# PSUM bank for the mixing transposes in the last steps of the pair pipeline, and the wait that protects bank 0

A Trainium2 kernel in raw Bass, reviewed for correctness before it was run.

## The reference

~~~python
import numpy as np
import jax
import jax.numpy as jnp
def _softmax(x, axis=-1):
    return jax.nn.softmax(x, axis=axis)
def _gelu(x):
    return jax.nn.gelu(x, approximate=True)
def _silu(x):
    return jax.nn.silu(x)
def _sigmoid(x):
    return jax.nn.sigmoid(x)
def _layernorm(x, axis=-1, eps=1e-05):
    m = jnp.mean(x, axis=axis, keepdims=True)
    v = jnp.var(x, axis=axis, keepdims=True)
    return (x - m) / jnp.sqrt(v + eps)
def _scatter_add(tgt, idx, src, axis=0):
    return tgt.at[idx].add(src)
def _segment_sum(src, seg, n):
    return jax.ops.segment_sum(src, seg, n)
kernel_name = 'mk_xattn_ffn_d1_seqx_r4_0a30d2'
def setup_inputs(seed: int=0):
    np.random.seed(seed)
    _w = jnp.asarray
    def _rec_inputs():
        import jax
        import jax.numpy as jnp
        _rk = jax.random.key(seed)
        x = -0.0003929 + 0.9999 * jax.random.normal(jax.random.fold_in(_rk, 1), (128, 128, 256), jnp.float32)
        _lenS = 128 - jax.random.randint(jax.random.fold_in(_rk, 7), (128,), 0, max(1, 128 // 4) + 1, jnp.int32)
        _lenS2 = 128 - jax.random.randint(jax.random.fold_in(_rk, 8), (128,), 0, max(1, 128 // 4) + 1, jnp.int32)
        _ctx_1024P = jax.random.normal(jax.random.fold_in(_rk, 11), (128, 16, 256), jnp.float32)
        _ctx_1024c = jax.random.dirichlet(jax.random.fold_in(_rk, 511), 0.3 * jnp.ones((16,), jnp.float32), (128, 128))
        _ctx_1024t = jnp.einsum('bsk,bkd->bsd', _ctx_1024c, _ctx_1024P)
        _ctx_1024t = _ctx_1024t * jax.lax.rsqrt(jnp.mean(jnp.square(_ctx_1024t)) + 1e-12) * 0.953939
        ctx_1024 = 2.81802e-05 + 1.00001 * (_ctx_1024t + 0.3 * jax.random.normal(jax.random.fold_in(_rk, 611), (128, 128, 256), jnp.float32))
        return (x, ctx_1024)
    x, ctx_1024 = _rec_inputs()
    def _L0_xattn_setup():
        import jax, jax.numpy as jnp
        import numpy as np
        import math
        D_MODEL = 256
        N_HEADS = 16
        C = 1
        B, L = (8, 512)
        def _glorot(key, fan):
            lim = np.sqrt(6.0 / (fan + fan)).astype(np.float32)
            return jax.random.uniform(key, (fan, fan), jnp.float32, -lim, lim)
        key = jax.random.key(seed)
        ks = jax.random.split(key, 7)
        queries = jax.random.normal(ks[0], (B, L, D_MODEL), jnp.float32)
        keys = jax.random.normal(ks[1], (B, L, D_MODEL), jnp.float32)
        values = jax.random.normal(ks[2], (B, L, D_MODEL), jnp.float32)
        wq = _glorot(ks[3], D_MODEL)
        wk = _glorot(ks[4], D_MODEL)
        wv = _glorot(ks[5], D_MODEL)
        wo = _glorot(ks[6], D_MODEL)
        return {'queries': queries, 'keys': keys, 'values': values, 'wq': wq, 'wk': wk, 'wv': wv, 'wo': wo}
    _L0_xattn_all = _L0_xattn_setup()
    _L0_xattn_in = {k: v for k, v in _L0_xattn_all.items() if k in ('wq', 'wk', 'wv', 'wo')}
    del _L0_xattn_all
    def _L0_ffn_setup():
        import jax, jax.numpy as jnp
        import numpy as np
        def _ste(w, w_q):
            return w + jax.lax.stop_gradient(w_q - w)
        def quantize_w8_per(w, axis):
            amax = jnp.clip(jnp.max(jnp.abs(w), axis=axis, keepdims=True), 1e-08, None)
            scale = 127.0 / amax
            w_q = jnp.clip(jnp.round(w * scale), -128.0, 127.0) / scale
            return _ste(w, w_q)
        def quantize_a16(x):
            amax = jnp.clip(jnp.max(jnp.abs(x)), 1e-08, None)
            scale = 32767.0 / amax
            x_q = jnp.clip(jnp.round(x * scale), -32768.0, 32767.0) / scale
            return _ste(x, x_q)
        key = jax.random.key(seed)
        k1, k2, k3 = jax.random.split(key, 3)
        d_model, d_ff = (256, 1024)
        x = jax.random.normal(k1, (4, 512, d_model), dtype=jnp.float32)
        W_in = jax.random.normal(k2, (d_model, d_ff), dtype=jnp.float32) / np.sqrt(d_model)
        b_in = jnp.zeros((d_ff,), dtype=jnp.float32)
        W_out = jax.random.normal(k3, (d_ff, d_model), dtype=jnp.float32) / np.sqrt(d_ff)
        b_out = jnp.zeros((d_model,), dtype=jnp.float32)
        return {'x': x, 'W_in': W_in, 'b_in': b_in, 'W_out': W_out, 'b_out': b_out}
    _L0_ffn_all = _L0_ffn_setup()
    _L0_ffn_in = {k: v for k, v in _L0_ffn_all.items() if k in ('W_in', 'b_in', 'W_out', 'b_out')}
    del _L0_ffn_all
    return {'x': x, 'ctx_1024': ctx_1024, 'L0_xattn_wq': _L0_xattn_in['wq'], 'L0_xattn_wk': _L0_xattn_in['wk'], 'L0_xattn_wv': _L0_xattn_in['wv'], 'L0_xattn_wo': _L0_xattn_in['wo'], 'L0_ffn_W_in': _L0_ffn_in['W_in'], 'L0_ffn_b_in': _L0_ffn_in['b_in'], 'L0_ffn_W_out': _L0_ffn_in['W_out'], 'L0_ffn_b_out': _L0_ffn_in['b_out']}
def reference(x, ctx_1024, L0_xattn_wq, L0_xattn_wk, L0_xattn_wv, L0_xattn_wo, L0_ffn_W_in, L0_ffn_b_in, L0_ffn_W_out, L0_ffn_b_out):
    import jax
    import jax.numpy as jnp
    def _L0_xattn_ref(queries, keys, values, wq, wk, wv, wo):
        import jax, jax.numpy as jnp
        import numpy as np
        import math
        D_MODEL = 256
        N_HEADS = 16
        C = 1
        B, L = (8, 512)
        def _glorot(key, fan):
            lim = np.sqrt(6.0 / (fan + fan)).astype(np.float32)
            return jax.random.uniform(key, (fan, fan), jnp.float32, -lim, lim)
        Bv, Lv, _ = queries.shape
        H = N_HEADS
        Dh = D_MODEL // N_HEADS
        Q = (queries @ wq).reshape(Bv, Lv, H, Dh).transpose(0, 2, 3, 1)
        K = (keys @ wk).reshape(Bv, Lv, H, Dh).transpose(0, 2, 3, 1)
        V = (values @ wv).reshape(Bv, Lv, H, Dh).transpose(0, 2, 3, 1)
        corr = jnp.fft.irfft(jnp.fft.rfft(Q, axis=-1) * jnp.conj(jnp.fft.rfft(K, axis=-1)), n=Lv, axis=-1)
        k_top = int(math.floor(C * math.log(Lv)))
        top_vals, top_idx = jax.lax.top_k(corr, k_top)
        w = jax.nn.softmax(top_vals, axis=-1)
        t = jnp.arange(Dh)
        out = jnp.zeros_like(V)
        for i in range(k_top):
            gather_idx = (t[None, None, :] - top_idx[..., i]) % Dh
            rolled = jnp.take_along_axis(V, gather_idx[..., None], axis=2)
            out = out + w[..., i, None] * rolled
        out = out.transpose(0, 2, 1, 3).reshape(Bv, Lv, D_MODEL)
        return out @ wo
    def _L0_ffn_ref(x, W_in, b_in, W_out, b_out):
        import jax, jax.numpy as jnp
        import numpy as np
        def _ste(w, w_q):
            return w + jax.lax.stop_gradient(w_q - w)
        def quantize_w8_per(w, axis):
            amax = jnp.clip(jnp.max(jnp.abs(w), axis=axis, keepdims=True), 1e-08, None)
            scale = 127.0 / amax
            w_q = jnp.clip(jnp.round(w * scale), -128.0, 127.0) / scale
            return _ste(w, w_q)
        def quantize_a16(x):
            amax = jnp.clip(jnp.max(jnp.abs(x)), 1e-08, None)
            scale = 32767.0 / amax
            x_q = jnp.clip(jnp.round(x * scale), -32768.0, 32767.0) / scale
            return _ste(x, x_q)
        W_in_sim = quantize_w8_per(W_in, axis=0)
        W_out_sim = quantize_w8_per(W_out, axis=1)
        x_sim = quantize_a16(x)
        hidden = jax.nn.gelu(x_sim @ W_in_sim + b_in, approximate=False)
        hidden_sim = quantize_a16(hidden)
        out = hidden_sim @ W_out_sim + b_out
        return out
    x = x + _L0_xattn_ref(_layernorm(x, axis=-1), ctx_1024, ctx_1024, L0_xattn_wq, L0_xattn_wk, L0_xattn_wv, L0_xattn_wo)
    x = x + _L0_ffn_ref(_layernorm(x, axis=-1), L0_ffn_W_in, L0_ffn_b_in, L0_ffn_W_out, L0_ffn_b_out)
    return x
_drawn_inputs = setup_inputs
def setup_inputs(seed=0):
    import zlib
    import numpy as np
    out = dict(_drawn_inputs(seed))
    spreads = {'L0_ffn_b_in': (0.0, 0.1), 'L0_ffn_b_out': (0.0, 0.1)}
    factors = {}
    for name, (base, spread) in spreads.items():
        noise = np.random.default_rng([zlib.crc32(name.encode()), seed]).standard_normal(out[name].shape)
        drawn = base * np.exp(spread * noise) if base else spread * noise
        out[name] = jnp.asarray(drawn.astype(out[name].dtype))
    for name, factor in factors.items():
        out[name] = (out[name] * factor).astype(out[name].dtype)
    return out
~~~

## The kernel before

This version passed the check below.

Parts that the change does not touch are left out, as marked.

~~~python
from contextlib import ExitStack
import concourse.bass as bass
from concourse import mybir
ALU = mybir.AluOpType
ACT = mybir.ActivationFunctionType
F32 = mybir.dt.float32
F16 = mybir.dt.float16
I16 = mybir.dt.int16
I32 = mybir.dt.int32
U32 = mybir.dt.uint32
AX_X = mybir.AxisListType.X
AX_XY = mybir.AxisListType.XY
RMAX = bass.bass_isa.ReduceOp.max
P = 128
HD = 16
NH = P // HD
NF = P // 2
KTOP = 4
UNROLL = 8
PEELED = 8
LAST = 5
INT16 = 32767.0
INT8 = 127.0
TINY = 1e-8
EPS = 1e-5
SAVED = 4
FINISH_AT = 4
OUT_AFTER = (5, 6, 7, 7)
C_DFT = 0
C_INV = C_DFT + P
C_ID = C_INV
C_MASK = C_ID + P
C_IOTA = C_MASK + P
C_LOW = C_IOTA + HD
C_KEEP = C_LOW + 1
C_ALL = C_KEEP + 3
W_UP = 64.0
Q_DOWN = 2.0 ** -22
G_UP = P / 2.0
CORR_UP = W_UP * W_UP * Q_DOWN * G_UP
def constants():
# ... lines 42 to 67 left out
    table[:, C_KEEP + 2] = (1 - keep) * Q_DOWN
    return table.astype(np.float32), inv16
def xattn_ffn_kernel(nc, x, ctx_in, ctx_turned, wq, wk, wv, wo, w_in, b_in, w_out, b_out, table, inv_table, out, x1_dram, h_dram):
    B, L, D = x.shape
    FF = w_in.shape[0]
    DC = D // P
    FC = FF // P
    PAIRS = B // 2
    QUADS = B // 4
    assert L == P and DC == 2 and (PAIRS - PEELED) % UNROLL == 0 and QUADS % 2 == 0
    x_v = x.rearrange("(n b) l d -> n l b d", b=2)
    c_v = ctx_in.rearrange("(n b) l d -> n l b d", b=2)
# ... lines 80 to 82 left out
    with ExitStack() as ctx:
        def sb(name, shape, dt):
            return ctx.enter_context(nc.sbuf_tensor(name, shape, dt))
        def sem(name):
            return ctx.enter_context(nc.semaphore(name))
        cst = sb("cst", [P, C_ALL], F32)
        dft = cst[:, C_DFT:C_DFT + P]
        ident = cst[:, C_ID:C_ID + P]
        mask = cst[:, C_MASK:C_MASK + P]
        low = cst[:, C_LOW:C_LOW + 1]
# ... lines 93 to 98 left out
        wout16 = sb("wout16", [P, FC, D], F16)
        xnt = sb("xnt", [P, PAIRS, DC, 2, P], F32)
        xq = xnt[:, :, :, :, :].bitcast(F16).rearrange("p n c b l -> p (n c b l)").rearrange(
            "p (q s c t) -> p q s c t", q=QUADS, s=2, c=DC)
        b_in_sb = sb("b_in_sb", [P, FC], F32)
        b_out_sb = sb("b_out_sb", [P, D], F32)
        xmax = sb("xmax", [P, PAIRS], F32)
        hmax = sb("hmax", [P, QUADS, FC], F32)
        win_max = sb("win_max", [P, FC], F32)
# ... lines 108 to 115 left out
        ARENA = 14700
        arena = sb("arena", [P, ARENA], F32)
        at = [0]
        def cut(n, words, shape):
            a = at[0]
            at[0] += n * words
            assert at[0] <= ARENA
            return [arena[:, a + k * words:a + (k + 1) * words].rearrange(shape[0], **shape[1]) for k in range(n)]
        PAIR = ("p (b d) -> p b d", dict(b=2))
        FOUR = ("p (c b l) -> p c b l", dict(c=2, b=2))
# ... lines 126 to 131 left out
        HALVES = ("p (s k) -> p s k", dict(s=2))
# ... lines 133 to 139 left out
        vt = cut(2, 512, FOUR)
        mt = cut(1, 512, FOUR)[0]
        ot16 = cut(1, 512, HALVES)[0].bitcast(F16).rearrange("p s (c b l) -> p s c b l", c=2, b=2)
        SMALL = ("p (g k) -> p g k", dict(g=4))
# ... lines 144 to 153 left out
        wmix = cut(1, 64, ("p (g r) -> p g r", dict(g=4)))[0]
        wrep = cut(1, 512, ("p (g r h) -> p g r h", dict(g=4, r=HD)))[0]
        st1 = cut(1, 12, PAIR)[0]
        st2 = cut(1, 12, PAIR)[0]
# ... lines 158 to 160 left out
        rs2 = cut(2, 2, ("p (b d) -> p b d", dict(b=2)))
        nm1 = cut(2, 2, ("p (b d) -> p b d", dict(b=2)))
        nm2 = cut(2, 2, ("p (b d) -> p b d", dict(b=2)))
        half = cut(1, 2, ("p (b d) -> p b d", dict(b=2)))[0]
        raw = xnt[:, :, :, :, :].rearrange("p n c b l -> p (n c b l)")[:, PAIRS * 512 - 10240:PAIRS * 512]
        w_in_raw = raw[:, 0:2048].rearrange("p (c d) -> p c d", c=FC)
        w_out_raw = raw[:, 2048:4096].rearrange("p (c n) -> p c n", c=FC)
        w_in_i = raw[:, 4096:5120].bitcast(I16).rearrange("p (c d) -> p c d", c=FC)
        w_out_i = raw[:, 5120:6144].bitcast(I16).rearrange("p (c d) -> p c d", c=FC)
        w_in_qt = raw[:, 6144:8192].rearrange("p (c d) -> p c d", c=FC)
        w_attn_raw = raw[:, 8192:10240].rearrange("p (w c n) -> p w c n", w=4, c=DC)
        at = [0]
        hidden_in = cut(1, SAVED * 512, ("p (f t) -> p f t", dict(f=SAVED)))[0]
        xi = hidden_in[:, 0, :].bitcast(I16).rearrange("p (c n t) -> p c n t", c=2, n=2)
        hid = cut(2, 512, ("p (k) -> p k", {}))
        hq = [v.bitcast(I16) for v in cut(4, 256, ("p (k) -> p k", {}))]
        halls = cut(2, FC * 512, ("p (f t) -> p f t", dict(f=FC)))
        gbuf = [v.rearrange("p f t -> p (f t)").bitcast(F16).rearrange("p (s f t) -> p s f t", s=2, f=FC) for v in halls]
        yq = cut(1, 2048, ("p (m b d) -> p m b d", dict(m=2, b=4)))[0]
        bank = [ctx.enter_context(nc.psum_tensor(f"bank{n}", [P, 512], F32)) for n in range(8)]
        four = lambda n: bank[n][:, :].rearrange("p (c b l) -> p c b l", c=2, b=2)
        freq = lambda n: bank[n][:, :].rearrange("p (c r b f) -> p c r b f", c=2, r=2, b=2)
        pair = lambda n: bank[n][:, :].rearrange("p (b d) -> p b d", b=2)
        names = """const_in direct_in weights_in w_in_loaded ffn_in w_in_rounded w_in_back w_in_ready
            half_ready p1 p2 rstd1 rstd2 ln1 ln1_stats ln2_stats front_cf front_fx
            cf_out fx_out v_done k_done q_done vt_out q_out q_patched terms_done sums_done inv_done
            sc_top hd_done top_done shift_done exp_done w16_done wrep_done mt_done mt_out ot_done
            ot_out ot_low fx_low cf_low sum_high cs_ready ct_high ct_ready w_high w_split y_done x1_done xn1_done xnt_done xnt_out xmax_part x_chain w_chain ln_chain
            wo_chain sc_chain xmax_all xmax_done x_scale wtop_all xi_done xhi_done xlo_done b_mm
            b_gelu b_max hmax_part hmax_all h_scale c_mm c_gelu c_hq c_hi c_lo c_y c_x1b
            c_out""".split()
        S = {n: sem("s_" + n) for n in names}
        s_x_in = [sem(f"s_x_in{n}") for n in range(UNROLL)]
        s_t_in = sem("s_t_in")
        s_c_in = [sem(f"s_c_in{n}") for n in range(2)]
        s_x1_st = sem("s_x1_st")
        s_x1_ld = [sem(f"s_x1_ld{n}") for n in range(2)]
        s_h_st = [sem(f"s_h_st{n}") for n in range(2)]
        s_h_ld = sem("s_h_ld")
        s_out = [sem(f"s_out{n}") for n in range(2)]
        def wait(eng, s, n):
            if isinstance(n, int) and n <= 0:
                return
            eng.wait_ge(s, n)
        def upto(n):
            return min(n, PAIRS) if isinstance(n, int) else n
        s_passed = sem("s_passed")
        def wait_apart(eng, s, n):
            eng.wait_ge(s, n)
            if not isinstance(n, int):
                eng.sem_inc(s_passed, 1)
        def steps(eng, step, last=LAST):
            for t in range(PEELED):
                step(t, t % UNROLL)
            with eng.Fori(PEELED // UNROLL, PAIRS // UNROLL) as j:
                for k in range(UNROLL):
                    step(j * UNROLL + k, k)
            for t in range(PAIRS, PAIRS + last):
                step(t, t % UNROLL)
        def active(t, lagged):
            if isinstance(t, int):
                return 0 <= t - lagged < PAIRS
            return True
        def landed(t, n):
            return 16 * (t // 2 + 1) if isinstance(t, int) else (t - n % 2) * 8 + 16
        NEW = FC - SAVED
        block = ctx.enter_context(nc.Block())
        @block.sync
        def _(sp):
            sp.dma_start(w_in_raw, w_in.rearrange("(c p) d -> p c d", p=P)).then_inc(S["w_in_loaded"], 16)
            sp.dma_start(cst[:, :], table).then_inc(S["const_in"], 16)
            def rows(v, p):
                if isinstance(p, int):
                    return v[p]
                names = "abcde"[:len(v.shape) - 1]
                return v[(bass.ds(p, 1),) + (slice(None),) * (len(v.shape) - 1)].rearrange(
                    f"n {' '.join(names)} -> (n {names[0]}) {' '.join(names[1:])}")
            def load_x(t, n):
                wait(sp, S["x1_done"], t - (UNROLL - 1))
                sp.dma_start(xin[n], rows(x_v, t)).then_inc(s_x_in[n], 16)
            def load_context(t, n):
                wait(sp, S["front_cf"], t - 1)
                sp.dma_start(cin[n % 2], rows(c_v, t)).then_inc(s_c_in[n % 2], 16)
            def load_turned(p):
                wait(sp, S["ct_ready"], p)
                sp.dma_start(cturn, rows(ctx_turned, p)).then_inc(s_t_in, 16)
            load_x(0, 0)
            for n, w in enumerate((wq, wv, wo, wk)):
                sp.dma_start(w_attn_raw[:, n, :, :], w.rearrange("(c p) n -> p c n", p=P)).then_inc(S["weights_in"], 16)
            load_context(0, 0)
            sp.dma_start(w_out_raw, w_out.rearrange("(c p) n -> p c n", p=P)).then_inc(S["ffn_in"], 16)
            sp.dma_start(inv16[:, :, :, :], inv_table).then_inc(S["direct_in"], 16)
            load_x(1, 1)
            load_context(1, 1)
            sp.dma_start(b_in_sb[:, :], b_in.rearrange("(c p) -> p c", p=P), allow_slow_non_contiguous=True).then_inc(S["ffn_in"], 16)
            sp.dma_start(b_out_sb[:, :], b_out.rearrange("(a n) -> a n", a=1).broadcast_to([P, D])).then_inc(S["ffn_in"], 16)
            def step(t, n):
                if active(t, 0) and not (isinstance(t, int) and t < 2):
                    load_x(t, n)
                if active(t, 1) and not (isinstance(t, int) and t < 3):
                    load_context(t - 1, n - 1)
                if active(t, LAST + 1):
                    p = t - (LAST + 1)
                    wait(sp, S["x1_done"], p + 1)
                    sp.dma_start(rows(x1_v, p), x1).then_inc(s_x1_st, 16)
                if active(t, 2):
                    load_turned(t - 2)
            steps(sp, step, LAST + 1)
            sp.wait_ge(s_x1_st, 16 * PAIRS)
            def store_hidden(q, m):
                sp.wait_ge(S["b_gelu"], q * FC + (FC + SAVED))
                sp.dma_start(rows(h_dram, q), halls[m][:, 0:SAVED, :].rearrange("p f t -> p (f t)")).then_inc(s_h_st[m], 16)
            with sp.Fori(0, QUADS // 2) as i:
                for m in range(2):
                    store_hidden(i * 2 + m, m)
            sp.wait_ge(s_h_st[0], 16 * (QUADS // 2))
            def load_hidden(q):
                wait(sp, S["c_hq"], (q - 1) * FC + SAVED)
                sp.dma_start(hidden_in.rearrange("p f t -> p (f t)"), rows(h_dram, q)).then_inc(s_h_ld, 16)
            def load_x1(q, m):
                wait(sp, s_out[m], 16 * ((q - m) // 2) if isinstance(q, int) else (q - m) * 8)
                sp.dma_start(yq[:, m, :, :], rows(x1_q, q)).then_inc(s_x1_ld[m], 16)
            def store(q, m):
# ... lines 284 to 298 left out
            for m in range(2):
                sp.wait_ge(s_out[m], 16 * (QUADS // 2))
        @block.tensor
        def _(pe):
            pe.wait_ge(S["const_in"], 16)
            pe.wait_ge(S["w_in_rounded"], 1)
            for f in range(FC):
                for c in range(DC):
                    last = nc.tensor.transpose(bank[f][:, c * P:(c + 1) * P], w_in_qt[:, f, c * P:(c + 1) * P], ident)
                last.then_inc(S["w_in_back"], 1)
            pe.wait_ge(S["direct_in"], 16)
            pe.wait_ge(S["w_split"], 1)
            pe.wait_ge(S["w_in_ready"], 2)
            PARTS = ((0, 0), (1, 0), (0, 1))
            def dft_context(p, n):
                m = n % 2
                wait(pe, s_c_in[m], landed(p, n))
                wait(pe, S["cf_low"], p)
                for c in range(DC):
                    for b in range(2):
                        last = nc.tensor.matmul(freq(1)[:, c, :, b, :], cin[m][:, b, c * P:(c + 1) * P], dft, start=True, stop=True)
                last.then_inc(S["front_cf"], 1)
            def dft_norm(p, n):
                m = n % 2
                wait(pe, S["ln1"], p + 1)
                wait(pe, S["fx_low"], p)
                for c in range(DC):
                    for b in range(2):
                        last = nc.tensor.matmul(freq(2)[:, c, :, b, :], xn[:, b, c * P:(c + 1) * P], dft, start=True, stop=True)
                last.then_inc(S["front_fx"], 1)
            def project_k(p):
                wait(pe, S["cf_low"], p + 1)
                wait(pe, S["terms_done"], p)
                for r in range(2):
                    for c in range(DC):
                        for n, (i, j) in enumerate(PARTS):
                            last = nc.tensor.matmul(bank[3][:, r * D:(r + 1) * D], cf16[:, i, c, r, :], w16[:, j, 3, c, :],
                                                    start=c == 0 and n == 0, stop=c == DC - 1 and n == 2)
                last.then_inc(S["k_done"], 1)
            def project_q(p):
                wait(pe, S["fx_low"], p + 1)
                wait(pe, S["q_patched"], p)
                for r in range(2):
                    for c in range(DC):
                        for n, (i, j) in enumerate(PARTS):
                            last = nc.tensor.matmul(bank[4][:, r * D:(r + 1) * D], fx16[:, i, c, r, :], w16[:, j, 0, c, :],
                                                    start=c == 0 and n == 0, stop=c == DC - 1 and n == 2)
                last.then_inc(S["q_done"], 1)
            def project_v(p, n):
                wait(pe, S["ct_ready"], p + 1)
                wait(pe, S["vt_out"], p)
                for e in range(DC):
                    for c in range(DC):
                        for k, (i, j) in enumerate(PARTS):
                            last = nc.tensor.matmul(bank[6][:, e * D:(e + 1) * D], w16[:, j, 1, c, e * P:(e + 1) * P],
                                                    ct16[:, i, c, :], start=c == 0 and k == 0, stop=c == DC - 1 and k == 2)
                last.then_inc(S["v_done"], 1)
            def mixing(p):
                wait(pe, S["wrep_done"], p + 1)
                wait(pe, S["x1_done"], p)
                for c in range(DC):
                    for b in range(2):
                        last = nc.tensor.transpose(four(0)[:, c, b, :], wrep[:, 2 * c + b, :, :].rearrange("p r h -> p (r h)"), ident)
                last.then_inc(S["mt_done"], 1)
            def turn_ln2(p, n):
                wait(pe, S["xn1_done"], p + 1)
                wait(pe, S["ot_out"], upto(p + 2))
                for c in range(DC):
                    for b in range(2):
                        last = nc.tensor.transpose(four(7)[:, c, b, :], xn1[:, b, c * P:(c + 1) * P], ident)
                last.then_inc(S["xnt_done"], 1)
            def attend(p, n):
                wait(pe, S["mt_out"], p + 1)
                wait(pe, S["vt_out"], p + 1)
                wait(pe, S["xnt_out"], p - 1)
                for c in range(DC):
                    for b in range(2):
                        last = nc.tensor.matmul(four(7)[:, c, b, :], vt[n % 2][:, c, b, :], mt[:, c, b, :], start=True, stop=True)
                last.then_inc(S["ot_done"], 1)
            def project_out(p):
                wait(pe, S["ot_low"], p + 1)
                wait(pe, S["mt_out"], p + 1)
                for b in range(2):
                    for c in range(DC):
                        for n, (i, j) in enumerate(PARTS):
                            last = nc.tensor.matmul(pair(0)[:, b, :], ot16[:, i, c, b, :], w16[:, j, 2, c, :],
                                                    start=c == 0 and n == 0, stop=c == DC - 1 and n == 2)
                last.then_inc(S["y_done"], 1)
            def inverse(p):
                wait(pe, S["cs_ready"], p + 1)
                wait(pe, S["top_done"], p)
                for e in range(DC):
                    for k in range(2):
                        for n, (i, j) in enumerate(PARTS):
                            last = nc.tensor.matmul(bank[5][:, e * D:(e + 1) * D], cs16[:, i, k, e * P:(e + 1) * P],
                                                    inv16[:, j, k, :], start=k == 0 and n == 0, stop=k == 1 and n == 2)
                last.then_inc(S["inv_done"], 1)
            def step(t, n):
                if active(t, 1):
                    dft_context(t - 1, n - 1)
                if active(t, 5):
                    project_out(t - 5)
                if active(t, 1):
                    dft_norm(t - 1, n - 1)
                if active(t, 3):
                    project_v(t - 3, n - 3)
                if active(t, 4):
                    mixing(t - 4)
                if active(t, 1):
                    project_q(t - 1)
                if active(t, 4):
                    attend(t - 4, n - 4)
                if active(t, 2):
                    inverse(t - 2)
                if active(t, 1):
                    project_k(t - 1)
                if active(t, 5):
                    turn_ln2(t - 5, n - 5)
            steps(pe, step)
            pe.wait_ge(S["top_done"], PAIRS)
            pe.wait_ge(S["x1_done"], PAIRS)
            pe.wait_ge(S["xnt_out"], PAIRS)
            def hidden(q, f, b):
                for s in range(2):
                    for c in range(DC):
                        rhs = xq[:, bass.ds(q, 1), s, c, :].rearrange("p q t -> p (q t)")
                        last = nc.tensor.matmul(bank[b][:, :], win16[:, c, f * P:(f + 1) * P], rhs,
                                                start=s == 0 and c == 0, stop=s == 1 and c == DC - 1)
                return last
            with pe.Fori(0, QUADS) as q:
                pe.wait_ge(S["xlo_done"], q + 1)
                for f in range(FC):
                    pe.wait_ge(S["b_gelu"], q * FC + (f + 1))
                    hidden(q, f, f).then_inc(S["b_mm"], 1)
            pe.wait_ge(S["b_gelu"], (QUADS + 1) * FC)
            def output(q, m, tchunk):
                wait(pe, S["c_out"], (q - 1) * 4 + (tchunk + 1))
                for f in range(FC):
                    wait(pe, S["c_lo"], q * FC + (f + 1))
                    for s in range(2):
                        last = nc.tensor.matmul(bank[4 + tchunk][:, 0:D], gbuf[m][:, s, f, tchunk * P:(tchunk + 1) * P],
                                                wout16[:, f, :], start=f == 0 and s == 0, stop=f == FC - 1 and s == 1)
                last.then_inc(S["c_y"], 1)
            def last_in_bank(k):
                return max(n for n in range(NEW) if n % 4 == k % 4)
            def quad(q, m, has_hidden, has_output):
                for f in range(SAVED, FC):
                    k = f - SAVED
                    if has_hidden:
                        wait(pe, S["c_gelu"], q * NEW + (k - 3) if k > 3 else (q - 1) * NEW + (last_in_bank(k) + 1))
                        hidden(q, f, k % 4).then_inc(S["c_mm"], 1)
                    for tchunk in range(4):
                        if has_output and f == OUT_AFTER[tchunk]:
                            output(q - 1, 1 - m, tchunk)
            quad(0, 0, True, False)
# ... lines 454 to 459 left out
        def _(act):
# ... lines 461 to 473 left out
            def step(t, n):
# ... lines 475 to 522 left out
                if active(t, 3):
                    p = t - 3
                    act.wait_ge(S["w16_done"], p + 1)
                    wait(act, S["mt_done"], p)
                    copy(wrep, wmix.unsqueeze(3).broadcast_to([P, 4, HD, NH]), "wrep_done")
                if active(t, 0):
                    act.wait_ge(S["rstd1"], t + 1)
                    wait(act, S["front_fx"], t)
                    normalize(xn, xin[n], rs1[n % 2], nm1[n % 2], "ln1")
                if active(t, 5):
                    p = t - 5
                    act.wait_ge(S["xnt_done"], p + 1)
                    dst = xnt[:, p, :, :, :] if isinstance(p, int) else xnt[:, bass.ds(p, 1), :, :, :].rearrange("p n c b l -> p (n c) b l")
                    copy(dst, four(7), "xnt_out")
            steps(act, step)
            act.wait_ge(S["x_scale"], 1)
# ... lines 539 to 542 left out
            def first(q, m):
                for f in range(FC):
                    act.wait_ge(S["b_mm"], q * FC + (f + 1))
                    wait(act, S["b_max"], (q - 2) * FC + (f + 1))
                    if f == 0:
                        wait(act, s_h_st[m], 16 * ((q - m) // 2) if isinstance(q, int) else (q - m) * 8)
                    gelu(halls[m][:, f, :], f, f, "b_gelu")
            first(0, 0)
# ... lines 551 to 558 left out
            def quad(q, m):
# ... lines 560 to 562 left out
                for f in range(SAVED, FC):
                    k = f - SAVED
                    act.wait_ge(S["c_mm"], q * NEW + (k + 1))
                    wait(act, S["c_hq"], q * FC + (f - 1) if k > 1 else (q - 1) * FC + (FC - 1 + k))
                    gelu(hid[(m * NEW + k) % 2], k % 4, f, "c_gelu")
                    if k > 0:
# ... lines 569 to 578 left out
        def _(pool):
# ... lines 580 to 582 left out
            def rstd(p, m, mv, rs, nm, stats, chain, taken, done):
                pool.wait_ge(S[stats], p + 1)
                wait_apart(pool, S[stats], p + 1)
                if not isinstance(p, int) or p > 1:
                    wait_apart(pool, S[taken], p - 1)
                nc.gpsimd.tensor_scalar(nm[m], mv[m][:, :, 0:1], -1.0, None, ALU.mult)
# ... lines 589 to 593 left out
            def step(t, n):
# ... lines 595 to 610 left out
                if active(t, 2):
                    p, m = t - 2, n % 2
                    pool.wait_ge(S["ct_high"], p + 1)
                    nc.gpsimd.tensor_tensor(ct16[:, 1], cturn, ct16[:, 0], ALU.subtract).then_inc(S["ct_ready"], 1)
                if isinstance(t, int) and t == 1:
                    pool.wait_ge(S["wo_chain"], 1)
                    nc.gpsimd.partition_all_reduce(wo_top, wo_part, P, RMAX).then_inc(S["wtop_all"], 1)
# ... lines 618 to 622 left out
            def bias(q, m):
                wait(pool, s_x1_ld[m], 16 * ((q - m) // 2 + 1) if isinstance(q, int) else (q - m) * 8 + 16)
                nc.gpsimd.tensor_tensor(yq[:, m, :, :], yq[:, m, :, :], b_out_sb[:, :].unsqueeze(1).broadcast_to([P, 4, D]),
                                        ALU.add).then_inc(S["c_x1b"], 1)
# ... lines 627 to 630 left out
        def _(dve):
            V = nc.vector
# ... lines 633 to 644 left out
            round_rows(w_in_raw, win_max, win_up, w_in_i)
            V.tensor_copy(w_in_qt, w_in_i).then_inc(S["w_in_rounded"], 1)
            dve.wait_ge(S["w_high"], 1)
            flat = lambda v: v.rearrange("p w c n -> p (w c n)")
            V.scalar_tensor_tensor(flat(w16[:, 1]), flat(w_attn_raw), W_UP, flat(w16[:, 0]), ALU.mult, ALU.subtract).then_inc(S["w_split"], 1)
            for f in range(FC // 2, FC):
                dve.wait_ge(S["w_in_back"], f + 1)
                last = V.tensor_copy(win16[:, :, f * P:(f + 1) * P], bank[f][:, 0:D].rearrange("p (c e) -> p c e", c=DC))
            last.then_inc(S["w_in_ready"], 1)
            dve.wait_ge(S["w_in_ready"], 2)
            def round_w_out(part):
                if part == 0:
                    dve.wait_ge(S["ffn_in"], 48)
                    link(V.tensor_reduce(wout_max[:, :], w_out_raw, AX_X, ALU.max, apply_absolute_value=True))
                elif part == 1:
                    link(V.tensor_scalar(wout_max[:, :], wout_max[:, :], TINY, None, ALU.max))
                    link(V.reciprocal(wout_up[:, :], wout_max[:, :]))
                    link(V.tensor_scalar(wout_up[:, :], wout_up[:, :], INT8, None, ALU.mult))
                    V.tensor_reduce(wo_part, wout_max[:, :], AX_X, ALU.max).then_inc(S["wo_chain"], 1)
                elif part == 2:
                    link(V.tensor_tensor(w_out_i, w_out_raw, wout_up[:, :].unsqueeze(2).broadcast_to([P, FC, D]), ALU.mult))
                else:
                    link(V.tensor_copy(wout16[:, :, :], w_out_i))
            def statistics1(t, n):
                wait(dve, s_x_in[n], 16 * (t // UNROLL + 1) if isinstance(t, int) else (t - n) * (16 // UNROLL) + 16)
                wait(dve, S["ln1_stats"], t)
                for b in range(2):
                    last = V.bn_stats(st1[:, b, :], xin[n][:, b, :])
                last.then_inc(S["ln_chain"], 1)
            def moments1(t, n):
                m = n % 2
                wait_apart(dve, S["ln_chain"], t + 1)
                if not isinstance(t, int) or t > 1:
                    wait_apart(dve, S["rstd1"], t - 1)
                for b in range(2):
                    last = V.bn_aggr(mv1[m][:, b, :], st1[:, b, :])
                last.then_inc(S["ln1_stats"], 1)
            def spread(p, n):
                m = n % 2
                dve.wait_ge(S["hd_done"], p + 1)
                V.tensor_tensor(hot, cst[:, C_IOTA:C_IOTA + HD].unsqueeze(1).unsqueeze(3).broadcast_to([P, 4, HD, KTOP]),
                                head_dim_i.unsqueeze(2).broadcast_to([P, 4, HD, KTOP]), ALU.is_equal).then_inc(S["w_chain"], 1)
                dve.wait_ge(S["exp_done"], p + 1)
                V.tensor_reduce(ssum[:, :, 0:1], ex[m], AX_X, ALU.add).then_inc(S["w_chain"], 1)
            def select(p, n):
                m = n % 2
                dve.wait_ge(S["w_chain"], p * 5 + (chain[0] + 1))
                V.tensor_tensor(hot, hot, ex[m].unsqueeze(2).broadcast_to([P, 4, HD, KTOP]), ALU.mult).then_inc(S["w_chain"], 1)
                dve.wait_ge(S["w_chain"], p * 5 + (chain[0] + 2))
                V.reciprocal(rsum[:, :, 0:1], ssum[:, :, 0:1]).then_inc(S["w_chain"], 1)
                dve.wait_ge(S["w_chain"], p * 5 + (chain[0] + 3))
                wait(dve, S["wrep_done"], p)
                V.tensor_reduce(wmix, hot, AX_X, ALU.add).then_inc(S["w_chain"], 1)
            def weigh(p):
                dve.wait_ge(S["w_chain"], p * 5 + (chain[0] + 5))
                V.tensor_tensor(wmix, wmix, rsum[:, :, 0:1].broadcast_to([P, 4, HD]), ALU.mult).then_inc(S["w16_done"], 1)
            def mix_out(p):
                dve.wait_ge(S["mt_done"], p + 1)
                wait(dve, S["ot_done"], p)
                V.tensor_tensor(mt.rearrange("p c b l -> p (c b) l"), four(0).rearrange("p c b l -> p (c b) l"),
                                mask.unsqueeze(1).broadcast_to([P, 4, P]), ALU.mult).then_inc(S["mt_out"], 1)
            def take_low(dst, src, high, ready, done, p):
                dve.wait_ge(S[ready], p + 1)
                V.tensor_tensor(dst, src, high, ALU.subtract).then_inc(S[done], 1)
            def patch_q(p):
                dve.wait_ge(S["q_out"], p + 1)
                V.scalar_tensor_tensor(qs[:, 2, :], bank[4][:, D:2 * D], drop, qs[:, 2, :], ALU.mult, ALU.add).then_inc(S["q_patched"], 1)
            def products(p):
                dve.wait_ge(S["k_done"], p + 1)
                wait(dve, S["cs_ready"], p)
                ps = bank[3][:, :].rearrange("p (r e) -> p r e", r=2)
                V.tensor_tensor(prod[:, 0, :, :], qs[:, 0:2, :], ps, ALU.mult)
                dve.wait_ge(S["q_patched"], p + 1)
                V.tensor_tensor(prod[:, 1, :, :], qs[:, 1:3, :], ps, ALU.mult).then_inc(S["terms_done"], 1)
            def residual(p, n):
                dve.wait_ge(S["y_done"], p + 1)
                wait(dve, s_x1_st, p * 16)
                wait(dve, S["xn1_done"], p)
                V.scalar_tensor_tensor(x1, pair(0), 1.0 / W_UP, xin[n], ALU.mult, ALU.add).then_inc(S["x1_done"], 1)
            def statistics2(p):
                dve.wait_ge(S["x1_done"], p + 1)
                wait(dve, S["ln2_stats"], p)
                for b in range(2):
                    last = V.bn_stats(st2[:, b, :], x1[:, b, :])
                last.then_inc(S["x_chain"], 1)
            def moments2(p, n):
                m = n % 2
                wait_apart(dve, S["x_chain"], p + 1)
                if not isinstance(p, int) or p > 1:
                    wait_apart(dve, S["rstd2"], p - 1)
                for b in range(2):
                    last = V.bn_aggr(mv2[m][:, b, :], st2[:, b, :])
                last.then_inc(S["ln2_stats"], 1)
            def magnitude(p, n):
                wait_apart(dve, S["xn1_done"], p + 1)
                V.tensor_reduce(xmax[:, bass.ds(p, 1)], xn1, AX_XY, ALU.max, apply_absolute_value=True).then_inc(S["xmax_part"], 1)
            def top_values(p, n):
                m = n % 2
                wait_apart(dve, S["inv_done"], p + 1)
                for g in range(4):
                    last = V.max(top[m][:, g, :], four(5)[:, g // 2, g % 2, :])
                last.then_inc(S["sc_top"], 1)
            def top_places(p, n):
                m = n % 2
                dve.wait_ge(S["sc_top"], p * 2 + 1)
                wait(dve, S["exp_done"], p)
                V.tensor_tensor(shift, top[m][:, :, 0:KTOP], top[m][:, :, 0:1].broadcast_to([P, 4, KTOP]), ALU.subtract).then_inc(S["shift_done"], 1)
                for g in range(4):
                    last = V.max_index(lag[m][:, g, :], top[m][:, g, :], four(5)[:, g // 2, g % 2, :])
                last.then_inc(S["top_done"], 1)
            def negate_lags(p, n):
                m = n % 2
                dve.wait_ge(S["top_done"], p + 1)
                V.scalar_tensor_tensor(head_dim_i, lag[m][:, :, 0:KTOP], -1.0, low.unsqueeze(1).broadcast_to([P, 4, KTOP]),
                                       ALU.mult, ALU.add).then_inc(S["sc_top"], 1)
            def head_lags(p):
                dve.wait_ge(S["sc_top"], p * 2 + 2)
                V.tensor_scalar(head_dim_i, head_dim_i, HD - 1, None, ALU.bitwise_and).then_inc(S["hd_done"], 1)
            def step(t, n):
                if active(t, 1):
                    take_low(cf16[:, 1].rearrange("p c r k -> p (c r k)"), bank[1][:, :],
                             cf16[:, 0].rearrange("p c r k -> p (c r k)"), "cf_out", "cf_low", t - 1)
                if isinstance(t, int) and t == 1:
                    round_w_out(1)
                if active(t, 5):
# ... lines 770 to 787 left out
                if active(t, 0):
                    moments1(t, n)
                if isinstance(t, int) and t == 0:
                    round_w_out(0)
                if active(t, 3):
                    weigh(t - 3)
                if active(t, 1):
                    if isinstance(t, int) and t == 1:
                        round_w_out(2)
                    patch_q(t - 1)
                    if isinstance(t, int) and t == 2:
                        round_w_out(3)
                if active(t, 2):
# ... lines 801 to 817 left out
            then(V.tensor_scalar(wout_rel[:, :], wout_max[:, :], wo_topr, None, ALU.mult))
            dve.wait_ge(s_x1_st, 16 * PAIRS)
            dve.wait_ge(S["xmax_part"], PAIRS)
            then(V.tensor_reduce(xm_part, xmax[:, :], AX_X, ALU.max))
            dve.wait_ge(S["xmax_all"], 1)
# ... lines 823 to 827 left out
            def round_x(q):
# ... lines 829 to 835 left out
                V.tensor_tensor(xq[:, bass.ds(q, 1), 1, :, :].rearrange("p q c t -> p (q c t)"),
                                xi.rearrange("p c n t -> p (c n t)"),
                                xq[:, bass.ds(q, 1), 0, :, :].rearrange("p q c t -> p (q c t)"),
                                ALU.subtract).then_inc(S["xlo_done"], 1)
            dve.wait_ge(S["xnt_out"], PAIRS)
            round_x(0)
            def largest(q, m):
# ... lines 843 to 865 left out
            def round_h(q, m, has_output=True):
# ... lines 867 to 876 left out
                for f in range(1, FC):
                    high(f)
                    rest(f - 1)
                    if has_output and f >= FINISH_AT and f - FINISH_AT < 3:
                        finish(q - 1, 1 - m, f - FINISH_AT)
                rest(FC - 1)
# ... lines 883 to 897 left out
_INS = ["x", "ctx_1024", "ctx_turned", "L0_xattn_wq", "L0_xattn_wk", "L0_xattn_wv", "L0_xattn_wo",
        "L0_ffn_W_in", "L0_ffn_b_in", "L0_ffn_W_out", "L0_ffn_b_out"]
def kernel(**inputs):
# ... lines 901 to 909 left out
    for name in _INS:
# ... lines 911 to 917 left out
        args.append(nc.dram_tensor(f"in_{name}", a.shape, _mybir.dt.from_np(a.dtype), kind="ExternalInput").ap())
    for name, table in zip(("table", "inverse_table"), constants()):
        arrays[name] = table
        args.append(nc.dram_tensor(name, table.shape, _mybir.dt.from_np(table.dtype), kind="ExternalInput").ap())
    shape = inputs["x"].shape
    args.append(nc.dram_tensor("out_0", shape, _mybir.dt.float32, kind="ExternalOutput").ap())
    args.append(nc.dram_tensor("x1_scratch", shape, _mybir.dt.float32, kind="Internal").ap())
    args.append(nc.dram_tensor("hidden_scratch", (shape[0] // 4, P, SAVED * 4 * P), _mybir.dt.float32, kind="Internal").ap())
    xattn_ffn_kernel(nc, *args)
    return _run(nc, [arrays], core_ids=[0]).results[0]["out_0"]
~~~

## The change

In the attention pipeline the mixing transposes and the output projection share PSUM bank 0, so `mixing(p)` must wait until the residual of the previous pair has left that bank. In the drain of the pipeline banks 1 and 2 are no longer used by the DFTs, so the last three pairs place their mixing matrices there, alternating between the two. The wait on `x1_done` then moves from `mixing` to `project_out`, which still writes bank 0. TensorE can so transpose the next mixing matrix while VectorE is still working on the previous residual.

~~~diff
--- before.py
+++ after.py
@@ -216,8 +216,10 @@
                 for k in range(UNROLL):
                     step(j * UNROLL + k, k)
             for t in range(PAIRS, PAIRS + last):
                 step(t, t % UNROLL)
+        def mixing_bank(p):
+            return 1 + p % 2 if isinstance(p, int) and p > PAIRS - 4 else 0
         def active(t, lagged):
             if isinstance(t, int):
                 return 0 <= t - lagged < PAIRS
             return True
@@ -354,12 +356,13 @@
                                                     ct16[:, i, c, :], start=c == 0 and k == 0, stop=c == DC - 1 and k == 2)
                 last.then_inc(S["v_done"], 1)
             def mixing(p):
                 wait(pe, S["wrep_done"], p + 1)
-                wait(pe, S["x1_done"], p)
+                if mixing_bank(p) == 0:
+                    wait(pe, S["x1_done"], p)
                 for c in range(DC):
                     for b in range(2):
-                        last = nc.tensor.transpose(four(0)[:, c, b, :], wrep[:, 2 * c + b, :, :].rearrange("p r h -> p (r h)"), ident)
+                        last = nc.tensor.transpose(four(mixing_bank(p))[:, c, b, :], wrep[:, 2 * c + b, :, :].rearrange("p r h -> p (r h)"), ident)
                 last.then_inc(S["mt_done"], 1)
             def turn_ln2(p, n):
                 wait(pe, S["xn1_done"], p + 1)
                 wait(pe, S["ot_out"], upto(p + 2))
@@ -377,8 +380,10 @@
                 last.then_inc(S["ot_done"], 1)
             def project_out(p):
                 wait(pe, S["ot_low"], p + 1)
                 wait(pe, S["mt_out"], p + 1)
+                if mixing_bank(p) != 0:
+                    wait(pe, S["x1_done"], p)
                 for b in range(2):
                     for c in range(DC):
                         for n, (i, j) in enumerate(PARTS):
                             last = nc.tensor.matmul(pair(0)[:, b, :], ot16[:, i, c, b, :], w16[:, j, 2, c, :],
@@ -700,9 +705,9 @@
                 V.tensor_tensor(wmix, wmix, rsum[:, :, 0:1].broadcast_to([P, 4, HD]), ALU.mult).then_inc(S["w16_done"], 1)
             def mix_out(p):
                 dve.wait_ge(S["mt_done"], p + 1)
                 wait(dve, S["ot_done"], p)
-                V.tensor_tensor(mt.rearrange("p c b l -> p (c b) l"), four(0).rearrange("p c b l -> p (c b) l"),
+                V.tensor_tensor(mt.rearrange("p c b l -> p (c b) l"), four(mixing_bank(p)).rearrange("p c b l -> p (c b) l"),
                                 mask.unsqueeze(1).broadcast_to([P, 4, P]), ALU.mult).then_inc(S["mt_out"], 1)
             def take_low(dst, src, high, ready, done, p):
                 dve.wait_ge(S[ready], p + 1)
                 V.tensor_tensor(dst, src, high, ALU.subtract).then_inc(S[done], 1)
~~~

## The check

The check is the build for the chip, then a run in the instruction-level simulator with its race detector on. The run must end, and the outputs must be finite and agree with the reference within bounds. The ways it can end:

A. it passes
B. a data race: two accesses to the same memory (SBUF, PSUM or DRAM) that nothing orders, a PSUM bank conflict among them
C. a semaphore race: a wait that different increments can meet, or an increment or clear that is not ordered with a wait and can change what the wait sees
D. deadlock or hang: instructions wait on each other for ever, whether the build finds the cycle, the simulator stops, or the run times out
E. NaN or inf turns up in an output or on the way
F. wrong values: finite, but they differ from the reference by more than the check allows
G. a read of memory that was never written or still holds another tile's data, or an access out of bounds
H. the build refuses the kernel: no space, an operand or instruction that the hardware rules do not allow, or a check of the builder such as low-precision accumulation
I. the chip stops the program with an error

## The review, before the run

**Which pairs move.** `PAIRS` is 64, so `p > PAIRS - 4` selects 61, 62 and 63, and only when `p` is a Python int. TensorE calls `mixing(t - 4)`, so these pairs fall at t = 65, 66, 67, all in the unrolled tail of `steps`. They get banks 2, 1, 2. Pair 60 (t = 64) and every loop trip get bank 0. The call of `mix_out` is in omitted lines, but any lag of 3 or more puts pair 61 at t ≥ 64, where it is an int. Producer and consumer therefore choose the same bank.

**Banks 1 and 2 against the DFTs.** The last `dft_context(63)` and `dft_norm(63)` are issued at t = 64. In that same step `project_q(63)` waits `fx_low` ≥ 64 and `project_k(63)` waits `cf_low` ≥ 64. `take_low` increments those after its own PSUM read, and it first waits for the high copy (`cf_out` is shown). Both readers of each bank are finished before TensorE reaches t = 65. No DFT runs later, because `active(t, 1)` is false from t = 65. The call for bank 2 is omitted; it presumably mirrors the one for bank 1.

**Bank 2 used twice.** `mixing(61)` and `mixing(63)` both write it. Between them TensorE passes `attend(61)`, which waits `mt_out` ≥ 62, so `mix_out(61)` has read the bank. `mixing(62)` is alone in bank 1.

**Bank 0.**
- `mixing(60)` still waits `x1_done` ≥ 60. `project_out(60)` waits `mt_out` ≥ 61 before it overwrites the mixing result.
- `project_out(61)` now waits `x1_done` ≥ 61, so `residual(60)` has read `pair(0)`. Pairs 62 and 63 wait for 62 and 63 in the same way.
- The condition is the complement of the one in `mixing`, so no pair loses its wait.

**Orders that the removed wait gave indirectly.**
- `ot16`: the copy for pair p waits on `attend(p)`. In TensorE order that follows `project_out(p - 1)`, the last reader.
- Bank 7: `attend(p)` waits `xnt_out` ≥ p - 1, and the preceding `project_out(p - 1)` waited `ot_low` ≥ p. `turn_ln2(p)` keeps its waits on `xn1_done` and `ot_out`. The dropped wait covered only earlier pairs' reads of bank 7.
- `mt`: `mix_out(p)` waits `ot_done` ≥ p, so `attend(p - 1)` has read it.
- `wrep`: the ScalarE copy waits `mt_done` ≥ p, and `mixing` waits `wrep_done` ≥ p + 1.
- `x1` and `xn1`: `residual` keeps its waits on `s_x1_st` and `xn1_done`.

**Hand-over to the FFN.** `hidden` writes all eight banks. TensorE first waits `x1_done` ≥ 64. That follows `project_out(63)`, which waited `mt_out` ≥ 64, so the last reads of banks 1 and 2 are over.

**Semaphore counts and deadlock.** No increment is added or removed. `x1_done` is raised only by VectorE, once per pair. The new wait in `project_out(p)` needs `residual(p - 1)`, which needs `project_out(p - 1)`, issued one step earlier. At t = p + 4, `turn_ln2(p - 1)` already waits `xn1_done` ≥ p, which implies that residual. The moved wait closes no cycle.

**PSUM bits, shapes, build.** `four(1)` and `four(2)` are the same [128, 2, 2, 128] fp32 views as `four(0)`. The fp32 transposes overwrite; bank 7 already mixes matmuls and transposes this way, and by the Trainium skill's PSUM page a start clears the accumulation bits of its own bank only, so groups elsewhere are untouched. The conditional expression parses as `(1 + p % 2) if … else 0`. Values and arithmetic order are unchanged, so the numerics are too.

**Least trust.** The reuse of bank 2 at t = 65 rests on the bank's omitted readers all being covered by `fx_low`. A further ScalarE read of that bank not implied by `fx_out` or by another wait before `mixing(61)` would race. The shown structure gives no reason for one.

A 92%, B 4%, C 1%, D 1%, E 0%, F 1%, G 0.5%, H 0.5%, I 0%.

Forecast: A

## The result

The version passed the check.

## Which parts matter

Each of these was run through the same check:

- the change without its part at lines 358 to 361 (from `wait(pe, S["x1_done"], p)`) of the kernel before: gave wrong values ("output 0 (128, 128, 256): relative error 5.072e+00 (under 2e-2 is asked for); farthest at (124, 0, 72): 1030.9847412109375 for 0.08102643489837646")
- the change without its part at lines 381 to 381 (from `for b in range(2):`) of the kernel before: passed the check

## Why

`PAIRS` is 64, so `mixing_bank` leaves bank 0 only for pairs 61, 62 and 63, which get banks 2, 1 and 2. TensorE calls `mixing(t - 4)`, so these fall at t = 65, 66 and 67, in the unrolled tail. Inside the loop `p` is not an int, and the function returns 0.

**Writer and reader must agree.** `mixing` writes `four(mixing_bank(p))` and `mix_out` reads `four(mixing_bank(p))`, ordered by `dve.wait_ge(S["mt_done"], p + 1)`. The first run with a part left out decides this place. With the old lines 358 to 361, TensorE transposes into bank 0 while `mix_out` reads banks 1 and 2, and the result is wrong values. The farthest element is in batch 124, which belongs to pair 62. That pair reads bank 1, last written by `dft_context(63)`. Those bytes are written and the read is ordered after them by the wait on `mt_done`, so the reported failure is wrong numbers, with nothing unwritten to read.

**Banks 1 and 2 must be free at t = 65.** The last DFTs are issued at t = 64. In the same step `project_q(63)` runs `wait(pe, S["fx_low"], p + 1)` and `project_k(63)` runs `wait(pe, S["cf_low"], p + 1)`. For bank 1, `take_low` raises `cf_low` after its own read. A slip to `p > PAIRS - 5` would move pair 60 to bank 1 at t = 64. There `mixing` stands before `project_k(63)`, so that wait would not yet protect the coefficients of `dft_context(63)`; whether an earlier wait does depends on lines left out (not run).

**Bank 2 serves twice.** `attend(61)` runs `wait(pe, S["mt_out"], p + 1)` before TensorE reaches `mixing(63)`. The same wait stands between any `mixing` and the next, so one spare bank would have been ordered as well (not run).

**Bank 0.** `mixing(p)` with p ≥ 61 no longer writes it, so its old wait on `x1_done` can go. `project_out(p)` still overwrites `pair(0)`, which `residual(p - 1)` reads. The change adds `wait(pe, S["x1_done"], p)` there, and the second run shows that the check passes without it.

The code gives a reason. `project_out(p)` is issued at t = p + 5. At t = p + 4 TensorE has issued `turn_ln2(p - 1)`, which runs `wait(pe, S["xn1_done"], p + 1)` with its own p, so at least p. The matrix `xn1` of pair p - 1 comes from its `x1`. On VectorE, `statistics2` waits `x1_done` and `moments2` waits `x_chain`. The instruction that raises `xn1_done` is in lines left out, but it can hardly precede that chain. On that reading the added wait is already implied.

In `mixing` the wait was not implied in this way. `mixing(p)` stands before `turn_ln2(p - 1)` in the same step, so the latest `turn_ln2` before it is `turn_ln2(p - 2)`.

**Counts and progress.** No increment changes. The added wait on `x1_done` in `project_out(p)` asks for the previous pair's residual, which needs `project_out(p - 1)`, issued one step earlier.

The runs do not settle whether the time saved is real, nor what the part in `mix_out` left out alone, or `mixing_bank` with another threshold, would give. The readers of bank 2 in the lines left out are covered by the pass, not by quoted code.

## On a chip

The Trainium skill's PSUM page says that two engines on one bank and quadrant at once raise an error, so the banks now shared between the DFTs and the mixing rest on the waits holding in real timing as they did in the simulator. No chip run is shown, so neither that nor the intended overlap of the transposes with the residual is confirmed there.

## The review in hindsight

The forecast was right. The deciding step was the count that puts pairs 61 to 63 at t = 65 to 67, together with the observation that `project_q(63)` and `project_k(63)` wait for `fx_low` and `cf_low` of 64 before TensorE gets there. The check that `mixing` and `mix_out` choose the same bank was also the right one: the run without the part in `mixing` broke that agreement and gave wrong values.

One conclusion was left undrawn. Under "Bank 0" the review rests the protection of `pair(0)` on the new wait: "`project_out(61)` now waits `x1_done` ≥ 61, so `residual(60)` has read `pair(0)`", and concludes that "no pair loses its wait". The run without that wait passed. The review had the reason in hand under deadlock, where it says that at t = p + 4 `turn_ln2(p - 1)` "already waits `xn1_done` ≥ p, which implies that residual". It used this only to exclude a cycle, and did not conclude that the wait in `project_out` adds no order.

## What to carry to other kernels

When a buffer of one stage is moved to another bank for some trips only, check that producer and consumer evaluate the same choice for every trip; a mismatch can read old but written data and give wrong numbers. Count the first trip that uses the borrowed bank against the last wait that proves its former readers done. When a wait is moved, look at what the same engine has already waited for at the new place: here the moved wait could be left out and the check still passed.
